# A change to a kernel

A Trainium2 kernel in raw Bass. Each change is traced through the code before it is run; then its result is given, and at the end why.

## The inputs

From the reference program:

~~~python
kernel_name = 'mk_gnn_resnorm_d4_gnn_r8_17ee26'
~~~

The reference program's inputs, by name, type and shape:

~~~text
x: float32 [6250, 64]
src: int32 [200000]
dst: int32 [200000]
edge_attr_32: float32 [200000, 32]
edge_attr_4: float32 [200000, 4]
edge_type_33: int32 [200000]
edge_type_64: int32 [200000]
L0_gnn_w1: float32 [32, 32]
L0_gnn_b1: float32 [32]
L0_gnn_w2: float32 [32, 1024]
L0_gnn_b2: float32 [1024]
L1_gnn_weight: float32 [8, 64, 64]
L1_gnn_w_comp: float32 [64, 8]
L1_gnn_loop_weight: float32 [64, 64]
L1_gnn_bias: float32 [64]
L2_gnn_weight: float32 [64, 64]
L2_gnn_bias: float32 [64]
L3_gnn_relation_emb: float32 [32, 64]
~~~

## The kernel

This version passes the check below. Parts that the changes do not touch are left out, as marked.

~~~python
from contextlib import ExitStack
import concourse.bass as bass
from concourse import mybir
ALU = mybir.AluOpType
ACT = mybir.ActivationFunctionType
F32 = mybir.dt.float32
I32 = mybir.dt.int32
U32 = mybir.dt.uint32
BF16 = mybir.dt.bfloat16
AX = mybir.AxisListType.X
P = 128
N, D, E = 6250, 64, 200000
# ... lines 13 to 15 left out
EP = 125
ET = E // EP
GS = 2 * P
BG = 8
BT = 2 * BG
NG = -(-(E + NC * (GS - 1)) // GS)
NB = -(-NG // BG)
NB += NB % 2
NG = NB * BG
NT = NG * 2
SLOTS = NG * GS
MUL, HID, SH, NBAS, NREL1 = 16, 32, 4, 8, 64
NREL3 = 32
HP = 3 * HID
RA = HP + 16
R_SH, R_SRC, R_LANE, R_COEF = HP, HP + 4, HP + 5, HP + 8
RB = 4
# ... lines 33 to 43 left out
class Chain:
    def __init__(self, eng, sem):
        self.eng, self.sem, self.n = eng, sem, 0
    def step(self, ins):
        self.n += 1
        ins.then_inc(self.sem, 1)
    def sync(self):
        self.eng.wait_ge(self.sem, self.n)
    def do(self, ins):
        self.step(ins)
        self.sync()
    def restart(self):
        self.eng.sem_clear(self.sem)
        self.n = 0
def hold(eng, turn, sem, val):
    eng.wait_ge(sem, val)
    eng.sem_inc(turn, 1)
def alloc(nc, ctx):
    def sb(name, shape, dt=F32):
        return ctx.enter_context(nc.sbuf_tensor(name, shape, dt))
# ... lines 64 to 68 left out
def rank_phase(nc, g, x, src, dst, rec_a, rec_b):
    with ExitStack() as ctx:
        sb, ps, sem = alloc(nc, ctx)
# ... lines 72 to 96 left out
        chain_s = sem("rank_chain")
# ... lines 98 to 118 left out
        def _(sp):
# ... lines 120 to 130 left out
            with sp.Fori(0, m_a) as m:
                sp.dma_start(ra[:, bass.ds(m, 1), :], fill[:, :]).then_inc(filled, 16)
            with sp.Fori(0, m_b) as m:
                sp.dma_start(rb[:, bass.ds(m, 1), :], fill_b[:, :]).then_inc(filled, 16)
# ... lines 135 to 206 left out
def stage_phase(nc, g, type33, stage_b):
    with ExitStack() as ctx:
        sb, _, sem = alloc(nc, ctx)
# ... lines 210 to 213 left out
        loaded, chain_s, packed, stored = (sem("st_" + n) for n in ("loaded", "chain", "packed", "stored"))
# ... lines 215 to 232 left out
def scatter_phase(nc, g, ea_t, ea4, type64, w1, b1, w_comp, rec_a):
    with ExitStack() as ctx:
        sb, ps, sem = alloc(nc, ctx)
        C = 16
# ... lines 237 to 240 left out
        M_ALL = HID + NBAS
# ... lines 242 to 246 left out
        rec = [sb(f"rec{q}", [EP, C, RA]) for q in range(2)]
# ... lines 248 to 261 left out
        chain_s = sem("s_chain")
# ... lines 263 to 268 left out
        turn = sem("s_turn")
        block = ctx.enter_context(nc.Block())
        @block.sync
        def _(sp):
# ... lines 273 to 276 left out
            with sp.Fori(0, NBLK // 2) as it:
                for q in range(2):
                    b = it * 2 + q
                    sp.wait_ge(edges_done, b + 1)
                    sp.dma_start(kinds[q][NREL1:K_ONE, :], ea_t[:, bass.ds(b * W, W)]).then_inc(in_loaded[q], 16)
                    sp.dma_start(t64[q][:, :], type64[:, bass.ds(b * W, W)].broadcast_to([NREL1, W])).then_inc(in_loaded[q], 16)
                    sp.wait_ge(sent[q], it * (16 * C) + 16)
                    sp.dma_start(rec[q][:, :, R_SH:R_SH + SH], ea4[:, bass.ds(b * C, C), :]).then_inc(sh_loaded[q], 16)
        @block.gpsimd
        def _(pool):
            for q in range(2):
                pool.dma_start(scrap[:, q, :], b1).then_inc(sent[q], 16)
            with pool.Fori(0, NBLK // 2) as it:
                for q in range(2):
# ... lines 291 to 294 left out
                    for j in range(C):
                        pool.indirect_dma_start(rec_a[:, :], bass.IndirectOffsetOnAxis(ap=slot[q][:, j:j + 1], axis=0),
                                                rec[q][:, j, :], None).then_inc(sent[q], 16)
# ... lines 298 to 300 left out
        def _(pe):
# ... lines 302 to 307 left out
            with pe.Fori(0, NBLK // 2) as it:
                for q in range(2):
# ... lines 310 to 313 left out
                    for j in range(C):
                        ins = pe.matmul(p_all[q][0:EP, j // 8, (j % 8) * M_ALL:(j % 8 + 1) * M_ALL], kinds[q][:, j * EP:(j + 1) * EP],
                                        w_all[:, :], start=True, stop=True)
                    ins.then_inc(edges_done, 1)
                    hold(pe, turn, hots, b + 1)
                    for k in range(2):
                        for j in range(C):
                            ins = pe.matmul(p_deg[k][:, 0:NC], ohl[:, k, j, :], ohh[:, k, j, :], start=False,
                                            stop=False, skip_group_check=True)
                    ins.then_inc(deg_done, 1)
        @block.scalar
        def _(act):
            act.sem_inc(acted, 4 * SEED)
            with act.Fori(0, NBLK // 2) as it:
                for q in range(2):
# ... lines 329 to 336 left out
                    for h in range(2):
                        act.activation(b4[:, h, :, 0:3 * HID].rearrange("p c (k m) -> p c k m", k=3),
                                       p4[:, h, :, 0:HID].unsqueeze(2).broadcast_to([EP, 8, 3, HID]), ACT.Silu).then_inc(acted, 1)
                    act.activation(r4[:, :, :, R_COEF:RA], p4[:, :, :, HID:M_ALL], ACT.Copy).then_inc(acted, 1)
# ... lines 341 to 400 left out
def bc(ap, shape):
    return ap.broadcast_to(shape)
# ... lines 403 to 407 left out
def norm_phase(nc, g, upd, scale, table, tag, bias=None, relu=False):
    with ExitStack() as ctx:
        sb, ps, sem = alloc(nc, ctx)
# ... lines 411 to 414 left out
        chain_s, var_done, root_done, x_done = both
# ... lines 416 to 418 left out
        def _(dve):
# ... lines 420 to 423 left out
            if bias is not None:
                ch.do(dve.tensor_tensor(upd[:, :, :], upd[:, :, :], bc(bias[:, :].unsqueeze(1), full), ALU.add))
# ... lines 426 to 428 left out
            ch.do(dve.tensor_reduce(stat[:, 0, :], y[:, :, :], AX, ALU.add))
            ch.do(dve.tensor_scalar(stat[:, 0, :], stat[:, 0, :], 1.0 / D, None, ALU.mult))
            ch.do(dve.tensor_tensor(y[:, :, :], y[:, :, :], bc(stat[:, 0, :].unsqueeze(2), full), ALU.subtract))
            ch.do(dve.tensor_tensor(upd[:, :, :], y[:, :, :], y[:, :, :], ALU.mult))
            ch.do(dve.tensor_reduce(stat[:, 1, :], upd[:, :, :], AX, ALU.add))
            ch.do(dve.tensor_scalar(stat[:, 2, :], stat[:, 1, :], 1.0 / D, LN_EPS, ALU.mult, ALU.add))
# ... lines 435 to 437 left out
            ch.do(dve.tensor_tensor(g["x"][:, :, :], y[:, :, :], bc(stat[:, 1, :].unsqueeze(2), full), ALU.mult))
# ... lines 439 to 449 left out
def times_phase(nc, g, src, weight, width, dst, tag, w=None):
    with ExitStack() as ctx:
        sb, ps, sem = alloc(nc, ctx)
        K = 7
        stage = sb("stage" + tag, [P, K, D])
        turned = sb("turned" + tag, [D, 8, P])
# ... lines 456 to 459 left out
        both = shared(g, ("staged", "turn_done", "copied", "out_done", "kept", "t_turn"))
        staged, turn_done, copied, out_done, kept, turn = both
# ... lines 462 to 471 left out
        def _(dve):
            dve.sem_inc(kept, 1)
            with dve.Fori(0, NC // K) as i:
                hold(dve, turn, kept, i + 1)
                dve.tensor_copy(stage[:, :, :], src[:, bass.ds(i * K, K), 0:D]).then_inc(staged, 1)
                hold(dve, turn, out_done, i + 1)
                dve.tensor_copy(dst[:, bass.ds(i * K, K), 0:width],
                                p_out[:, 0:K * width].rearrange("p (k d) -> p k d", d=width)).then_inc(kept, 1)
        @block.tensor
        def _(pe):
            pe.wait_ge(loaded, 16)
            with pe.Fori(0, NC // K) as i:
                hold(pe, turn, staged, i + 1)
                for k in range(K):
                    ins = pe.transpose(p_turn[:, k, :], stage[:, k, :], g["ident"][:, :])
                ins.then_inc(turn_done, 1)
                hold(pe, turn, copied, i + 1)
                for k in range(K):
                    ins = pe.matmul(p_out[:, k * width:(k + 1) * width], turned[:, k, :], w[:, :], start=True, stop=True)
                ins.then_inc(out_done, 1)
        @block.scalar
        def _(act):
            with act.Fori(0, NC // K) as i:
                hold(act, turn, turn_done, i + 1)
                act.activation(turned[:, 0:K, :], p_turn[:, 0:K, :], ACT.Copy).then_inc(copied, 1)
def all_blocks(eng, blocks, body):
    with eng.Fori(0, blocks // 2 - 1) as it:
        for q in range(2):
            body(it * 2 + q, q, it, 2)
    for q in range(2):
        body(blocks - 2 + q, q, blocks // 2 - 1, 1 - q)
def chunks(eng, gmap, word):
    v = eng.value_load(gmap[0:1, bass.ds(word, 1)], min_val=0, max_val=2 ** (CBITS * PACK) - 1)
    regs = [eng.to_reg((v >> (CBITS * f)) & (2 ** CBITS - 1)) for f in range(PACK)]
    return [eng.bass.s_assert_within(eng.snap(r), 0, NC - 1,
                                     skip_runtime_bounds_check_because="the map's entries are made with a minimum with NC - 1")
            for r in regs]
def add_groups(dve, ch, chunk, acc, part):
    for k, c in enumerate(chunk):
        at = acc[:, bass.ds(c, 1), :]
        ch.do(dve.tensor_tensor(at, at, part(k), ALU.add))
def product_phase(nc, g, x, w2, b2, rec_a, stage_b, rec_b, acc):
    with ExitStack() as ctx:
        sb, ps, sem = alloc(nc, ctx)
        COLS = 4 * MUL * MUL
        KH = HID + 1
        SB = ET // BT
        w2s, w_rest = sb("w2s", [KH, COLS]), sb("w_rest", [KH, COLS])
        w_part = [sb(f"w_part{k}", [KH, COLS], BF16) for k in range(3)]
        w_stack = [sb(f"w_stack{k}", [3 * KH, COLS], BF16) for k in range(2)]
        K3 = 3 * HID
        ident_b = sb("l0_ident_b", [P, P], BF16)
        rec = [sb(f"l0_rec{q}", [P, BT, RA]) for q in range(2)]
        idx = [sb(f"l0_idx{q}", [P, BT], U32) for q in range(2)]
        rcb = [sb(f"l0_rcb{q}", [EP, BT, RB]) for q in range(2)]
        hot = [sb(f"l0_hot{q}", [P, BT, P]) for q in range(2)]
        xg = [sb(f"l0_xg{q}", [P, BT, D]) for q in range(2)]
        feat = [sb(f"feat{q}", [P, BT, 6, MUL]) for q in range(2)]
# ... lines 530 to 535 stand in the diff
        p_rad = [ps(f"p_rad{q}", [P, COLS]) for q in range(3)]
        p_sum = ps("l0_sum", [P, BG, D])
# ... lines 538 to 546 stand in the diff
        def _(sp):
            sp.dma_start(w2s[0:HID, :], w2).then_inc(loaded, 16)
            sp.dma_start(w2s[HID:HID + 1, :], b2).then_inc(loaded, 16)
            sp.wait_ge(w_split, 1)
            for k, parts in enumerate(((0, 1, 2), (0, 1, 0))):
                for i, part in enumerate(parts):
                    sp.dma_start(w_stack[k][i * HID:(i + 1) * HID, :], w_part[part][0:HID, :]).then_inc(w_stacked, 16)
                    sp.dma_start(w_stack[k][K3 + i:K3 + i + 1, :], w_part[part][HID:KH, :]).then_inc(w_stacked, 16)
            def load(it, q):
                b = it * 2 + q
                sp.wait_ge(rec_used, b + 1)
                sp.dma_start(rec[q][:, :, :].rearrange("p (n k) r -> p n (k r)", k=2),
                             ra[:, bass.ds(b * BG, BG), :]).then_inc(rec_in[q], 16)
            for q in range(2):
                sp.dma_start(rcb[q][:, :, :], stage_b[:, q * BT:(q + 1) * BT, :]).then_inc(rcb_in[q], 16)
            with sp.Fori(0, SB // 2 - 1) as it:
                for q in range(2):
                    load(it, q)
                    sp.wait_ge(rcb_sent[q], it * (16 * BT) + 16 * BT)
                    sp.dma_start(rcb[q][:, :, :], stage_b[:, bass.ds((it * 2 + (q + 2)) * BT, BT), :]).then_inc(rcb_in[q], 16)
            with sp.Fori(SB // 2 - 1, NB // 2) as it:
                for q in range(2):
                    load(it, q)
# ... lines 570 to 576 stand in the diff
                ch.step(pool.tensor_copy(g["src_a"][:, bass.ds(b * BT, BT)], rec[q][:, :, R_SRC]))
                ch.step(pool.tensor_copy(g["lane_a"][:, bass.ds(b * BT, BT)], rec[q][:, :, R_LANE]))
                ch.sync()
                for j in range(BT):
                    pool.indirect_dma_start(xg[q][:, j, :], None, x[:, :],
# ... lines 582 to 622 stand in the diff
            pe.wait_ge(w_stacked, 12 * 16)
            pe.sem_inc(added, 1)
            pe.sem_inc(rad_done, 5)
            Q = BT // 4
            def turn_quad(b, q, k):
                hold(pe, turn, kept, b * Q + (k + SEED))
                for j in range(4):
                    part = rec[q][:, 4 * k + j, 0:HP].bitcast(BF16)
                    pe.transpose(p_turn[:, j, 0, :],
                                 part[:, 0:3 * HID], ident_b[:, :])
                    ins = pe.transpose(p_turn[:, j, 1, :], part[:, 3 * HID:6 * HID], ident_b[:, :])
                ins.then_inc(turned, 1)
            def tile(b, j):
                hold(pe, turn, tile_done, b * BT + (3 if j == 0 else j if j < 3 else j + 1))
                for i in range(2):
                    for h in range(2):
                        ins = pe.matmul(p_rad[j % 3][:, h * 512:(h + 1) * 512], hid_t[j // 4 % 2][0:K3 + 3 * (1 - i), j % 4, i, :],
                                        w_stack[i][0:K3 + 3 * (1 - i), h * 512:(h + 1) * 512], start=(i == 0), stop=(i == 1))
                ins.then_inc(rad_done, 1)
            def first_tiles(b, q, trip):
                hold(pe, turn, rec_in[q], trip * 16 + 16)
                turn_quad(b, q, 0)
                hold(pe, turn, kept, b * Q + (1 + SEED))
                tile(b, 0)
                turn_quad(b, q, 1)
                tile(b, 1)
                tile(b, 2)
            def body(b, q, it, left):
                for j in range(3, BT):
                    if j % 4 == 0:
                        hold(pe, turn, kept, b * Q + (j // 4 + 1 + SEED))
                    tile(b, j)
                    if j % 4 == 0 and j + 4 < BT:
                        turn_quad(b, q, j // 4 + 1)
                if left:
                    first_tiles(b + 1, 1 - q, it + q)
                hold(pe, turn, msg_done, b + 1)
                hold(pe, turn, added, b + 1)
                for j in range(BT):
                    ins = pe.matmul(p_sum[:, j // 2, :], hot[q][:, j, :], msg[:, j, :], start=(j % 2 == 0), stop=(j % 2 == 1))
                ins.then_inc(sum_done, 1)
            first_tiles(0, 0, 0)
            all_blocks(pe, NB, body)
        @block.vector
        def _(dve):
            ch = Chain(dve, chain_s)
            alpha = (2.0 * MUL) ** -0.5
            ch.step(dve.tensor_copy(ident_b[:, :], g["ident"][:, :]))
            for q in range(2):
                ch.step(dve.memset(hid_t[q][K3:K3 + 3, :, :, :], 1.0))
            ch.step(dve.memset(acc[:, :, :], 0.0))
            dve.wait_ge(loaded, 32)
            ch.step(dve.tensor_scalar(w2s[:, 0:MUL * MUL], w2s[:, 0:MUL * MUL], alpha, None, ALU.mult))
            ch.step(dve.tensor_scalar(w2s[:, MUL * MUL:COLS], w2s[:, MUL * MUL:COLS], alpha * 3.0 ** -0.5, None, ALU.mult))
            ch.sync()
            ch.do(dve.tensor_copy(w_part[0][:, :], w2s[:, :]))
            ch.do(dve.tensor_tensor(w_rest[:, :], w2s[:, :], w_part[0][:, :], ALU.subtract))
            ch.do(dve.tensor_copy(w_part[1][:, :], w_rest[:, :]))
            ch.do(dve.tensor_tensor(w_part[2][:, :], w_rest[:, :], w_part[1][:, :], ALU.subtract))
            dve.sem_inc(w_split, 1)
            ch.restart()
            dve.sem_inc(w_done, 1)
            lane3 = bc(g["row"][:, :].unsqueeze(1), [P, BT, P])
            dve.sem_inc(tile_done, 3)
            dve.sem_inc(rec_used, SEED)
            def hots(q, trip):
                dve.wait_ge(rec_in[q], trip * 16 + 16)
                ch.step(dve.tensor_tensor(hot[q][:, :, :], lane3, bc(rec[q][:, :, R_LANE:R_LANE + 1], [P, BT, P]), ALU.is_equal))
# ... lines 691 to 697 stand in the diff
                                          bc(w[:, 3].unsqueeze(2), [P, MUL, 3, MUL]),
                                          bc(f[:, j, 3:6, :].unsqueeze(1), [P, MUL, 3, MUL]), ALU.mult))
            def reduce(j, behind):
                dve.wait_ge(chain_s, ch.n - behind)
                ch.step(dve.tensor_reduce(red[:, j, :], prod[j % 3][:, :, :], AX, ALU.add))
# ... lines 703 to 708 stand in the diff
                dve.sem_inc(tile_done, 1)
                reduce(0, 2)
                dve.wait_ge(chain_s, ch.n - 1)
# ... lines 712 to 728 stand in the diff
                m1 = msg[:, :, MUL:D].rearrange("p t (w i) -> p t w i", i=3)
                ch.step(dve.tensor_tensor(msg[:, :, 0:MUL], red[:, :, 0:MUL], red[:, :, MUL:2 * MUL], ALU.add))
                ch.do(dve.tensor_tensor(m1, bc(red[:, :, 32:48].unsqueeze(3), [P, BT, MUL, 3]),
                                        bc(sh1.unsqueeze(2), [P, BT, MUL, 3]), ALU.mult))
                dve.sem_inc(rec_used, 1)
                ch.do(dve.tensor_tensor(msg[:, :, MUL:D], msg[:, :, MUL:D], red[:, :, 48:96], ALU.add))
                dve.sem_inc(msg_done, 1)
                if left:
                    hots(1 - q, it + q)
                def add(k):
                    if k == 0:
                        dve.wait_ge(sum_done, b + 1)
                    at = acc[:, bass.ds(chunk[k], 1), :]
                    ch.step(dve.tensor_tensor(at, at, p_sum[:, k:k + 1, :], ALU.add))
                if left:
                    first_tiles(b + 1, 1 - q, add)
                else:
                    for k in range(BG):
                        add(k)
                        ch.sync()
                ch.sync()
                dve.sem_inc(added, 1)
                ch.restart()
            hots(0, 0)
            first_tiles(0, 0)
            ch.sync()
            ch.restart()
            all_blocks(dve, NB, body)
            ch.do(dve.tensor_scalar(g["inv_out"][:, :], g["deg"][1][:, :], 1.0, None, ALU.max))
            ch.do(dve.reciprocal(g["inv_out"][:, :], g["inv_out"][:, :]))
def quad_blocks(eng, blocks, body):
    with eng.Fori(0, blocks // 4 - 1) as it:
        for u in range(4):
            body(it * 4 + u, u, it, 2)
    for u in range(4):
        body(blocks - 4 + u, u, blocks // 4 - 1, 1 if u < 3 else 0)
def relation_phase(nc, g, table, rec_a, z):
    with ExitStack() as ctx:
        sb, ps, sem = alloc(nc, ctx)
        idx = [sb(f"l1_idx{u}", [P, BT], U32) for u in range(4)]
        coef = [sb(f"coef{u}", [P, BT, NBAS]) for u in range(4)]
        hot = [sb(f"l1_hot{q}", [P, BT, P]) for q in range(2)]
        xg = [sb(f"l1_xg{u}", [P, BT, D]) for u in range(4)]
# ... lines 772 to 776 left out
        gathered = [sem(f"l1_gathered{u}") for u in range(4)]
        both = shared(g, ["h_" + n for n in ("row_ready", "coef_ready", "coef_used", "idx_ready", "hot_done", "outer_done", "sum_done",
                                             "turn", "chain", "added")])
        row_ready, coef_ready, coef_used, idx_ready, hot_done, outer_done, sum_done, turn, chain_s, added = both
# ... lines 781 to 784 left out
        def _(sp):
            sp.sem_inc(coef_ready, 4)
            with sp.Fori(0, NB // 4) as it:
                for u in range(4):
                    b = it * 4 + u
                    sp.wait_ge(coef_ready, b + 1)
                    for k in range(2):
                        sp.dma_start(coef[u][:, :, :].rearrange("p (n k) r -> p n k r", k=2)[:, :, k, :],
                                     ra[:, bass.ds(b * BG, BG), k, R_COEF:RA]).then_inc(coef_in[u], 16)
        @block.scalar
        def _(act):
            act.activation(p_row[:, 0:P], g["row"][:, :], ACT.Copy).then_inc(row_ready, 1)
            with act.Fori(0, NB // 4) as it:
                for u in range(4):
# ... lines 799 to 801 left out
                    act.activation(p_coef[u % 2][:, 0:BT * NBAS].rearrange("p (t n) -> p t n", n=NBAS), coef[u][:, :, :], ACT.Copy).then_inc(coef_ready, 1)
        @block.gpsimd
        def _(pool):
            with pool.Fori(0, NB // 4) as it:
                for u in range(4):
                    hold(pool, turn, idx_ready, it * 4 + (u + 1))
                    for j in range(BT):
                        pool.indirect_dma_start(xg[u][:, j, :], None, table[:, :],
                                                bass.IndirectOffsetOnAxis(ap=idx[u][:, j:j + 1], axis=0)).then_inc(gathered[u], 16)
                        if j % 8 == 7:
                            hold(pool, turn, gathered[u], it * (16 * BT) + 16 * (j + 1))
        @block.tensor
        def _(pe):
            pe.sem_inc(sum_done, SEED)
            with pe.Fori(0, NB // 2) as it:
                for q in range(2):
                    b = it * 2 + q
                    hold(pe, turn, hot_done, b + 1)
                    for k in range(BG):
                        hold(pe, turn, outer_done, b * BG + (k + 1))
                        hold(pe, turn, added, b * BG + (k + 1))
                        for j in range(2):
                            ins = pe.matmul(p_sum[k % 4][:, :], hot[q][:, 2 * k + j, :],
                                            outer[k % 3][:, j, :, :].rearrange("p b d -> p (b d)"), start=(j == 0), stop=(j == 1))
                        ins.then_inc(sum_done, 1)
        @block.vector
        def _(dve):
            ch = Chain(dve, chain_s)
# ... lines 830 to 834 left out
            dve.sem_inc(added, 4)
# ... lines 836 to 841 left out
            def body(b, u, it, left):
                chunk = []
                def add(k):
                    dve.wait_ge(sum_done, b * BG + (k + 1 + SEED))
                    at = z[:, bass.ds(chunk[k], 1), :]
                    ch.step(dve.tensor_tensor(at, at, p_sum[k % 4][:, :].unsqueeze(1), ALU.add))
                dve.wait_ge(gathered[u], it * (16 * BT) + 16 * BT)
                dve.wait_ge(coef_ready, b + 5)
                pc = p_coef[u % 2][:, 0:BT * NBAS].rearrange("p (t n) -> p t n", n=NBAS)
                for k in range(BG):
                    two = slice(2 * k, 2 * k + 2)
                    ch.step(dve.tensor_tensor(outer[k % 3][:, :, :, :], bc(pc[:, two, :].unsqueeze(3), [P, 2, NBAS, D]),
                                              bc(xg[u][:, two, :].unsqueeze(2), [P, 2, NBAS, D]), ALU.mult))
                    if k % PACK == 0:
                        chunk.extend(chunks(dve, g["map"][0], b * (BG // PACK) + k // PACK))
                    if k >= 2:
                        dve.wait_ge(chain_s, ch.n - 1)
                        add(k - 2)
                        dve.wait_ge(chain_s, ch.n - 1)
                    else:
                        ch.sync()
                    dve.sem_inc(outer_done, 1)
                    if k >= 3:
                        dve.sem_inc(added, 1)
                ch.sync()
                dve.sem_inc(coef_used, 1)
                if left == 2:
                    dve.tensor_copy(idx[u][:, :], g["src_a"][:, bass.ds((b + 4) * BT, BT)]).then_inc(idx_ready, 1)
                if left:
                    hots((u + 1) % 2, b + 1)
                for k in (BG - 2, BG - 1):
                    ch.sync()
                    add(k)
                ch.sync()
                dve.sem_inc(added, 3)
                ch.restart()
# ... lines 878 to 880 left out
def basis_phase(nc, g, z, wt, acc):
    with ExitStack() as ctx:
        sb, ps, sem = alloc(nc, ctx)
        K = NBAS * D // P
        w = sb("basis_w", [P, K, D])
        stage = sb("b_stage", [P, K, P])
        turned = sb("b_turned", [P, K, P])
        p_turn = ps("b_turn", [P, K, P])
        p_out = ps("b_out", [P, D])
        loaded, staged, turn_done, copied, out_done, kept, turn = (sem("b_" + n) for n in (
# ... lines 891 to 897 left out
        def _(dve):
            dve.sem_inc(kept, 1)
            with dve.Fori(0, NC) as i:
                hold(dve, turn, kept, i + 1)
                dve.tensor_copy(stage[:, :, :].rearrange("p k d -> p (k d)").unsqueeze(1), z[:, bass.ds(i, 1), :]).then_inc(staged, 1)
                hold(dve, turn, out_done, i + 1)
                at = acc[:, bass.ds(i, 1), :]
                dve.tensor_tensor(at, at, p_out[:, :].unsqueeze(1), ALU.add).then_inc(kept, 1)
        @block.tensor
        def _(pe):
            pe.wait_ge(loaded, 16)
            with pe.Fori(0, NC) as i:
                hold(pe, turn, staged, i + 1)
                for k in range(K):
                    ins = pe.transpose(p_turn[:, k, :], stage[:, k, :], g["ident"][:, :])
                ins.then_inc(turn_done, 1)
                hold(pe, turn, copied, i + 1)
                for k in range(K):
                    ins = pe.matmul(p_out[:, :], turned[:, k, :], w[:, k, :], start=(k == 0), stop=(k == K - 1))
                ins.then_inc(out_done, 1)
        @block.scalar
        def _(act):
            with act.Fori(0, NC) as i:
                hold(act, turn, turn_done, i + 1)
                act.activation(turned[:, :, :], p_turn[:, :, :], ACT.Copy).then_inc(copied, 1)
# ... lines 923 to 931 left out
def spread_phase(nc, g, table, acc):
    with ExitStack() as ctx:
        sb, ps, sem = alloc(nc, ctx)
        idx = [sb(f"l2_idx{u}", [P, BT], U32) for u in range(4)]
        hot = [sb(f"l2_hot{q}", [P, BT, P]) for q in range(2)]
        xg = [sb(f"l2_xg{u}", [P, BT, D]) for u in range(4)]
        p_sum = [ps(f"l2_sum{q}", [P, BG, D]) for q in range(2)]
        p_row = ps("l2_row", [P, 512])
        gathered = [sem(f"l2_gathered{u}") for u in range(4)]
        both = shared(g, ["h_" + n for n in ("row_ready", "idx_ready", "hot_done", "sum_done", "added", "turn", "chain")])
        row_ready, idx_ready, hot_done, sum_done, added, turn, chain_s = both
# ... lines 943 to 945 left out
        def _(act):
            act.activation(p_row[:, 0:P], g["row"][:, :], ACT.Copy).then_inc(row_ready, 1)
            for u in range(4):
                act.activation(idx[u][:, :], g["src_a"][:, u * BT:(u + 1) * BT], ACT.Copy).then_inc(idx_ready, 1)
            with act.Fori(0, NB // 4 - 1) as it:
                for u in range(4):
                    b = it * 4 + u
                    hold(act, turn, sum_done, b + 1)
                    act.activation(idx[u][:, :], g["src_a"][:, bass.ds((b + 4) * BT, BT)], ACT.Copy).then_inc(idx_ready, 1)
        @block.gpsimd
        def _(pool):
            with pool.Fori(0, NB // 4) as it:
                for u in range(4):
                    hold(pool, turn, idx_ready, it * 4 + (u + 1))
                    for j in range(BT):
                        pool.indirect_dma_start(xg[u][:, j, :], None, table[:, :],
                                                bass.IndirectOffsetOnAxis(ap=idx[u][:, j:j + 1], axis=0)).then_inc(gathered[u], 16)
                    hold(pool, turn, gathered[u], it * (16 * BT) + 16 * BT)
        @block.tensor
        def _(pe):
            with pe.Fori(0, NB // 4) as it:
                for u in range(4):
# ... lines 968 to 971 left out
                    for j in range(BT):
                        ins = pe.matmul(p_sum[u % 2][:, j // 2, :], hot[u % 2][:, j, :], xg[u][:, j, :], start=(j % 2 == 0),
                                        stop=(j % 2 == 1))
                    ins.then_inc(sum_done, 1)
        @block.vector
        def _(dve):
# ... lines 978 to 980 left out
            dve.sem_inc(added, SEED)
# ... lines 982 to 987 left out
            def body(b, u, it, left):
                if left:
                    hots((u + 1) % 2, b + 1)
                chunk = [c for w in range(BG // PACK) for c in chunks(dve, g["map"][0], b * (BG // PACK) + w)]
                dve.wait_ge(sum_done, b + 1)
                add_groups(dve, ch, chunk, acc, lambda k: p_sum[u % 2][:, k:k + 1, :])
                ch.restart()
                dve.sem_inc(added, 1)
# ... lines 996 to 998 left out
def scale_phase(nc, g, h, table):
    with ExitStack() as ctx:
# ... lines 1001 to 1003 left out
        chain_s, rooted, degreed, h_done = both
# ... lines 1005 to 1024 left out
def in_norm_phase(nc, g):
    with ExitStack() as ctx:
        _, _, sem = alloc(nc, ctx)
        chain_s = sem("in_chain")
# ... lines 1029 to 1043 left out
def load_src_order(nc, g, rec_b, rel_emb, rel_tab, rel_t):
    with ExitStack() as ctx:
        sb, ps, sem = alloc(nc, ctx)
        rec = sb("b_rec", [P, NG, 2, RB])
        sq = sb("rel_sq", [NREL3, D])
        p_rel = ps("p_rel", [D, NREL3])
        rec_in, rel_in = sem("ld_rec_in"), sem("ld_rel_in")
        both = shared(g, ("n_chain", "var_done", "root_done", "x_done"))
        chain_s, squared, rooted, turned = both
# ... lines 1053 to 1055 left out
        def _(sp):
            sp.dma_start(rel_tab[:, 0:D], rel_emb).then_inc(rel_in, 16)
            sp.dma_start(rec[:, :, :, :].rearrange("p n k r -> p n (k r)"),
                         rec_b.rearrange("(n p k) r -> p n (k r)", p=P, k=2)).then_inc(rec_in, 16)
        @block.tensor
        def _(pe):
            pe.wait_ge(rel_in, 16)
            pe.transpose(p_rel[:, :], rel_tab[:, 0:D], g["ident"][0:NREL3, 0:NREL3]).then_inc(turned, 1)
# ... lines 1064 to 1068 left out
        def _(dve):
# ... lines 1070 to 1075 left out
            dve.wait_ge(turned, 1)
            ch.step(dve.tensor_copy(rel_t[:, :], p_rel[:, :]))
            dve.wait_ge(rec_in, 16)
# ... lines 1079 to 1084 left out
def point_phase(nc, g, tab, parts, table, tag):
    with ExitStack() as ctx:
        sb, ps, sem = alloc(nc, ctx)
# ... lines 1088 to 1092 left out
        chain_s, squared, rooted, warped, done = both
# ... lines 1094 to 1125 left out
        def _(act):
# ... lines 1127 to 1130 left out
            act.activation(t[:, 5, :], t[:, 2, :], ACT.Exp, scale=-2.0).then_inc(warped, 1)
# ... lines 1132 to 1136 left out
def rows_phase(nc, g, rel_tab, rel_parts, lane_rel, rows_l, rows_r, list_i, list_e):
    with ExitStack() as ctx:
        sb, ps, sem = alloc(nc, ctx)
# ... lines 1140 to 1147 left out
        turned, chain_s, staged, split = both
# ... lines 1149 to 1151 left out
        def _(pe):
            for k, name in enumerate(("lane_b", "rel_b")):
                for c in range(n):
                    ins = pe.transpose(p_rows[k][:, c, :], g[name][:, c * P:(c + 1) * P], g["ident_b"][:, :])
                ins.then_inc(turned, 1)
        @block.vector
        def _(dve):
# ... lines 1159 to 1170 left out
            for k in range(2):
                dve.wait_ge(turned, k + 1)
# ... lines 1173 to 1187 left out
def hop_phase(nc, g, parts, rel_parts, lane_rel, rows_l, rows_r, list_i, list_e, table, acc, tag):
    with ExitStack() as ctx:
        sb, ps, sem = alloc(nc, ctx)
# ... lines 1191 to 1210 left out
        gathered = [sem(f"h_gathered{q}" + tag) for q in range(2)]
# ... lines 1212 to 1220 left out
        def _(sp):
            def lists(b, q):
                sp.dma_start(idx[q][:, :], list_i[:, bass.ds(b, 1), :].rearrange("p o w -> p (o w)")).then_inc(idx_in[q], 16)
            def edge_ends(b, q):
                sp.dma_start(ends[q][:, :, :].rearrange("p k w -> p (k w)"),
                             list_e[:, bass.ds(b, 1), :, :].rearrange("p o k w -> p (o k w)")).then_inc(ends_in[q], 16)
# ... lines 1227 to 1234 left out
            def body(b, q, it, left):
                if left == 2:
                    hold(sp, turn, tails_read, b + 2)
                    lists(b + 2, q)
                if left:
                    rows(b + 1, 3)
                if left == 2:
                    rows(b + 2, 1)
                    hold(sp, turn, ends_used, b + 2)
                    edge_ends(b + 2, q)
                    rows(b + 2, 2)
                    rows(b + 2, 0)
# ... lines 1247 to 1255 left out
        def _(pool):
            with pool.Fori(0, NW // 2) as it:
                for q in range(2):
                    b = it * 2 + q
                    hold(pool, turn, idx_in[q], it * 16 + 16)
                    for j in range(W):
                        if j % BT == 0:
                            hold(pool, turn, tails_used, b * HU + (j // BT + 1))
                        pool.indirect_dma_start(tg[q][:, j, :], None, table[:, :],
                                                bass.IndirectOffsetOnAxis(ap=idx[q][:, j:j + 1], axis=0)).then_inc(gathered[q], 16)
# ... lines 1266 to 1268 left out
        def _(pe):
            def words(b, u):
                return chunks(pe, g["map"][1], b * (N2 // PACK) + u)
            def pick(b, k, chunk):
# ... lines 1273 to 1281 left out
                for j in range(4):
                    ins = pe.matmul(p_rel[k % 2][:, j, 0:D + 2], rhot_t[u % 3][:, 4 * i + j, :], rel_parts[:, :], start=True, stop=True)
                ins.then_inc(picked, 1)
            def body(b, q, it, left):
                chunk = {}
                for u in range(HU):
                    if left:
                        for w in (u, u + HU):
                            chunk[w] = words(b + 1, w)
                    hold(pe, turn, added, b * HU + (u + 1))
                    hold(pe, turn, relu_done, b * HU + (u + 1))
                    for j in range(u * BT, u * BT + BT):
                        if j % HP8 == 0:
                            hold(pe, turn, edge_hot, b * (2 * HU) + (j // HP8 + 1))
                        ins = pe.matmul(p_sum[u % 2][:, j % BT // 2, :], hot[j // HP8 % 3][:, j % HP8, :], hg[:, j, 0:D],
                                        start=(j % 2 == 0), stop=(j % 2 == 1))
                        if j % HP8 == HP8 - 1:
                            ins.then_inc(sum_done, 1)
                    if left:
                        for k in range(2 * u, 2 * u + 2 if u < HU - 1 else Q):
                            pick(b + 1, k, chunk)
# ... lines 1303 to 1310 left out
        def _(act):
            def quads(b, which):
                for k in which:
                    hold(act, turn, picked, b * Q + (k + 1 + AHEAD))
                    act.activation(rg[:, 4 * k:4 * k + 4, :], p_rel[k % 2][:, :, 0:D + 2], ACT.Copy).then_inc(rel_taken, 1)
                    act.activation(hg[:, 4 * k:4 * k + 4, :], p_head[k % 3][:, :, 0:T_PICK], ACT.Copy).then_inc(taken, 1)
            def relations(u):
                for j in range(u * BT, u * BT + BT):
                    ins = act.activation(rg[:, j, 0:D], rg[:, j, 0:D], ACT.Copy, scale=sc[:, 19, j:j + 1])
                ins.then_inc(scaled, 1)
            def body(b, q, it, left):
                hold(act, turn, asked, b * (5 + HU) + 1)
                act.activation(sc[:, T:T + 2, :], sc[:, NORM:NORM + 2, :], ACT.Tanh).then_inc(told, 1)
                hold(act, turn, asked, b * (5 + HU) + 2)
                act.activation(sc[:, ROOTS:ROOTS + 2, :], sc[:, ROOTS_IN:ROOTS_IN + 2, :], ACT.Sqrt).then_inc(told, 1)
                hold(act, turn, asked, b * (5 + HU) + 3)
                act.activation(sc[:, SUB, :], sc[:, SUB_IN, :], ACT.Sqrt).then_inc(told, 1)
                hold(act, turn, asked, b * (5 + HU) + 4)
                act.activation(sc[:, LOG, :], sc[:, LOG_IN, :], ACT.Ln).then_inc(told, 1)
                hold(act, turn, asked, b * (5 + HU) + 5)
                relations(0)
                relations(1)
                for u in range(HU):
                    z = slice(u * BT, u * BT + BT)
                    hold(act, turn, asked, b * (5 + HU) + (6 + u))
                    act.activation(hg[:, z, 0:D], hg[:, z, 0:D], ACT.Relu).then_inc(relu_done, 1)
                    if u == 0:
                        relations(2)
                    elif left:
                        quads(b + 1, range(2 * u - 2, 2 * u))
                    if u == 1:
                        relations(3)
                if left:
                    quads(b + 1, range(2 * HU - 2, Q))
            act.activation(p_row[:, 0:P], g["row"][:, :], ACT.Copy).then_inc(row_ready, 1)
# ... lines 1346 to 1350 left out
        def _(dve):
# ... lines 1352 to 1357 left out
            dve.sem_inc(added, 2)
# ... lines 1359 to 1372 left out
            def hots(q, b, m):
                z = slice(m * HP8, m * HP8 + HP8)
                if m >= 3:
                    dve.wait_ge(sum_done, b * (2 * HU) + (m - 2))
# ... lines 1377 to 1384 left out
            def tails(q, it):
                dve.wait_ge(gathered[q], it * (16 * W) + 16 * W)
# ... lines 1387 to 1403 left out
            def body(b, q, it, left):
                h, t, r = hg, tg[q], rg
                def op(f):
                    for half in range(2):
# ... lines 1408 to 1416 left out
                        if ch.n > 1:
                            dve.wait_ge(chain_s, ch.n - 1)
# ... lines 1419 to 1538 left out
                def add_unit(u):
                    dve.wait_ge(sum_done, b * (2 * HU) + (2 * u + 2))
                    add_groups(dve, ch, chunk[u * BG:u * BG + BG], acc, lambda k: p_sum[u % 2][:, k:k + 1, :])
                    dve.sem_inc(added, 1)
                for u in range(HU):
# ... lines 1544 to 1552 left out
                    dve.wait_ge(scaled, b * HU + (u + 1))
# ... lines 1554 to 1575 left out
def unit_phase(nc, g, acc, ent, ent_from, ent_to, tab, tag):
    with ExitStack() as ctx:
        sb, ps, sem = alloc(nc, ctx)
        sq = sb("u_sq" + tag, [P, NC, D])
        t = sb("u_t" + tag, [P, 3, NC])
        kept = sem("u_kept" + tag)
        both = shared(g, ("u_chain", "u_squared", "u_rooted", "u_done"))
        chain_s, squared, rooted, done = both
# ... lines 1584 to 1586 left out
        def _(dve):
# ... lines 1588 to 1597 left out
            dve.wait_ge(kept, 16)
# ... lines 1599 to 1602 left out
        def _(sp):
            sp.dma_start(ent[:, :, :], ent_from.rearrange("(c p) d -> p c d", p=P)).then_inc(kept, 16)
            if ent_to is not None:
                sp.wait_ge(done, 1)
                store_nodes(sp, ent_to, ent, D, kept)
                sp.wait_ge(kept, 48)
# ... lines 1609 to 1631 left out
def run(nc, x, src, dst, ea_t, ea4, type33, type64, w1, b1, w2, b2, wt, w_comp, loop_w, bias1, w_l2, bias2, rel_emb, out):
    def dram(name, shape):
        return nc.dram_tensor(name, shape, F32, kind="Internal").ap()
    rec_a, rec_b = dram("rec_a", (SLOTS, RA)), dram("rec_b", (SLOTS, RB))
# ... lines 1636 to 1643 left out
        sb, _, _ = alloc(nc, top)
        g = {"nc": nc, "top": top, "sems": {}, "row": sb("row", [P, P]), "lane": sb("lane", [P, 1]),
             "ident": sb("ident", [P, P]), "inv_out": sb("inv_out", [P, NC]), "map": [None, sb("map1", [1, NG // PACK], I32)]}
        acc = sb("acc_nodes", [P, NC, D])
# ... lines 1648 to 1753 left out
~~~

## The check

Each version is built for the chip and then run in the instruction-level simulator with its race detector on. The run must end, and the outputs must be finite and agree with the reference within bounds. A version can fail by a data race, a semaphore race, a deadlock, NaN or inf, wrong values, a read of memory that it has not written, or a refusal by the build. The simulator fills memory that was never written with NaN and refuses most reads of bytes that still belong to an earlier tile.

## Change 1, to the kernel above

~~~diff
--- before.py
+++ after.py
@@ -530,6 +530,9 @@
         vec = sb("vec", [P, BT, 3 * MUL])
         hid_t = [sb(f"hid_t{q}", [3 * KH, 4, 2, P], BF16) for q in range(2)]
         prod = [sb(f"prod{k}", [P, 96, MUL]) for k in range(3)]
+        HALF = MUL // 2
+        DEALT = 4
+        dealt = sb("prod_dealt", [P, DEALT, 96, MUL])
         red = sb("red", [P, BT, 96])
         msg = sb("msg", [P, BT, D])
         p_turn = ps("l0_turn", [K3, 4, 2, P], BF16)
@@ -538,9 +541,11 @@
         loaded, rec_in = sem("l0_loaded"), [sem(f"rec_in{q}") for q in range(2)]
         gathered = [sem(f"l0_gathered{q}") for q in range(2)]
         rcb_in, rcb_sent = [sem(f"rcb_in{q}") for q in range(2)], [sem(f"rcb_sent{q}") for q in range(2)]
-        turned, kept, rad_done, tile_done, msg_done, sum_done, rec_used, w_done, turn, chain_s, pc, feat_done, w_split, w_stacked, added = (
+        (turned, kept, rad_done, tile_done, msg_done, sum_done, rec_used, w_done, turn, chain_s, pc, feat_done, w_split, w_stacked, added,
+         scaled, dealt_done, halved) = (
             sem("l0_" + n) for n in ("turned", "kept", "rad_done", "tile_done", "msg_done", "sum_done",
-                                     "rec_used", "w_done", "turn", "chain", "pool_chain", "feat_done", "w_split", "w_stacked", "added"))
+                                     "rec_used", "w_done", "turn", "chain", "pool_chain", "feat_done", "w_split", "w_stacked", "added",
+                                     "scaled", "dealt_done", "halved"))
         block = ctx.enter_context(nc.Block())
         ra = rec_a.rearrange("(n p k) r -> p n (k r)", p=P, k=2)
         @block.sync
@@ -570,7 +575,7 @@
         @block.gpsimd
         def _(pool):
             ch = Chain(pool, pc)
-            def one(it, q, scattering):
+            def features(it, q):
                 b = it * 2 + q
                 hold(pool, turn, rec_in[q], it * 16 + 16)
                 ch.step(pool.tensor_copy(idx[q][:, :], rec[q][:, :, R_SRC]))
@@ -582,41 +587,69 @@
                                             bass.IndirectOffsetOnAxis(ap=idx[q][:, j:j + 1], axis=0)).then_inc(gathered[q], 16)
                 hold(pool, turn, gathered[q], it * (16 * BT) + 16 * BT)
                 f, r = feat[q], rec[q]
-                x0 = xg[q][:, :, 0:MUL]
                 x1 = xg[q][:, :, MUL:D].rearrange("p t (u i) -> p t u i", i=3)
-                sh0, sh1 = r[:, :, R_SH:R_SH + 1], r[:, :, R_SH + 1:R_SH + SH]
+                sh1 = r[:, :, R_SH + 1:R_SH + SH]
                 v4 = vec[:, :, :].rearrange("p t (u i) -> p t u i", i=3)
-                ch.step(pool.tensor_tensor(v4, x1, bc(sh1.unsqueeze(2), [P, BT, MUL, 3]), ALU.mult))
-                ch.step(pool.tensor_tensor(f[:, :, 0, :], x0, bc(sh0, [P, BT, MUL]), ALU.mult))
-                ch.step(pool.tensor_copy(f[:, :, 2, :], x0))
-                for i in range(3):
-                    ch.step(pool.tensor_tensor(f[:, :, 3 + i, :], x1[:, :, :, i], bc(sh0, [P, BT, MUL]), ALU.mult))
-                ch.sync()
+                ch.do(pool.tensor_tensor(v4, x1, bc(sh1.unsqueeze(2), [P, BT, MUL, 3]), ALU.mult))
                 ch.do(pool.tensor_tensor(f[:, :, 1, :], v4[:, :, :, 0], v4[:, :, :, 1], ALU.add))
                 ch.do(pool.tensor_tensor(f[:, :, 1, :], f[:, :, 1, :], v4[:, :, :, 2], ALU.add))
                 pool.sem_inc(feat_done, 1)
                 ch.restart()
-                if scattering:
-                    hold(pool, turn, rcb_in[q], it * 16 + 16)
-                    for j in range(BT):
-                        pool.indirect_dma_start(rec_b[:, :], bass.IndirectOffsetOnAxis(ap=rcb[q][:, j, 3:4].bitcast(U32), axis=0),
-                                                rcb[q][:, j, :], None).then_inc(rcb_sent[q], 16)
-            with pool.Fori(0, SB // 2) as it:
-                for q in range(2):
-                    one(it, q, True)
+            def halves(b):
+                hold(pool, turn, dealt_done, b + 1)
+                for k in range(DEALT):
+                    o = dealt[:, k, :, :]
+                    ch.step(pool.tensor_tensor(o[:, :, 0:HALF], o[:, :, 0:HALF], o[:, :, HALF:MUL], ALU.add))
+                ch.sync()
+                pool.sem_inc(halved, 1)
+                ch.restart()
+            def scatters(it, q):
+                hold(pool, turn, rcb_in[q], it * 16 + 16)
+                for j in range(BT):
+                    pool.indirect_dma_start(rec_b[:, :], bass.IndirectOffsetOnAxis(ap=rcb[q][:, j, 3:4].bitcast(U32), axis=0),
+                                            rcb[q][:, j, :], None).then_inc(rcb_sent[q], 16)
+            features(0, 0)
+            scatters(0, 0)
+            with pool.Fori(0, SB // 2 - 1) as it:
+                features(it, 1)
+                halves(it * 2)
+                scatters(it, 1)
+                features(it + 1, 0)
+                halves(it * 2 + 1)
+                scatters(it + 1, 0)
+            features(SB // 2 - 1, 1)
+            halves(SB - 2)
+            scatters(SB // 2 - 1, 1)
             with pool.Fori(SB // 2, NB // 2) as it:
                 for q in range(2):
-                    one(it, q, False)
+                    features(it, q)
+                    halves(it * 2 + (q - 1))
+            halves(NB - 1)
             for q in range(2):
                 pool.wait_ge(rcb_sent[q], 16 * BT * (SB // 2))
         @block.scalar
         def _(act):
             act.sem_inc(kept, SEED)
-            with act.Fori(0, NB) as b:
+            def scaled_features(it, q):
+                hold(act, turn, rec_in[q], it * 16 + 16)
+                hold(act, turn, gathered[q], it * (16 * BT) + 16 * BT)
+                f, r = feat[q], rec[q]
+                x1 = xg[q][:, :, MUL:D].rearrange("p t (u i) -> p t i u", i=3)
+                act.activation(f[:, :, 2, :], xg[q][:, :, 0:MUL], ACT.Copy)
+                for j in range(BT):
+                    sh0 = r[:, j, R_SH:R_SH + 1]
+                    act.activation(f[:, j, 0, :], xg[q][:, j, 0:MUL], ACT.Copy, scale=sh0)
+                    ins = act.activation(f[:, j, 3:6, :], x1[:, j, :, :], ACT.Copy, scale=sh0)
+                ins.then_inc(scaled, 1)
+            def body(b, q, it, left):
                 for k in range(BT // 4):
                     hold(act, turn, turned, b * (BT // 4) + k + 1)
                     hold(act, turn, rad_done, b * BT + 4 * k + 1)
                     act.activation(hid_t[k % 2][0:K3, :, :, :], p_turn[:, :, :, :], ACT.Copy).then_inc(kept, 1)
+                if left:
+                    scaled_features(it + q, 1 - q)
+            scaled_features(0, 0)
+            all_blocks(act, NB, body)
         @block.tensor
         def _(pe):
             pe.wait_ge(w_done, 1)
@@ -691,7 +724,7 @@
             def products(b, q, j):
                 dve.wait_ge(rad_done, b * BT + (j + 1 + 5))
                 w = p_rad[j % 3][:, :].rearrange("p (a w u) -> p a w u", a=4, u=MUL)
-                f, o = feat[q], prod[j % 3]
+                f, o = feat[q], dealt[:, j - 1, :, :] if 1 <= j <= DEALT else prod[j % 3]
                 ch.step(dve.tensor_tensor(o[:, 0:48, :].rearrange("p (a w) u -> p a w u", a=3), w[:, 0:3],
                                           bc(f[:, j, 0:3, :].unsqueeze(2), [P, 3, MUL, MUL]), ALU.mult))
                 ch.step(dve.tensor_tensor(o[:, 48:96, :].rearrange("p (w i) u -> p w i u", i=3),
@@ -703,6 +736,7 @@
             EARLY = BG + 2
             def first_tiles(b, q, add=lambda k: None):
                 dve.wait_ge(feat_done, b + 1)
+                dve.wait_ge(scaled, b + 1)
                 products(b, q, 0)
                 products(b, q, 1)
                 dve.wait_ge(chain_s, ch.n - 2)
@@ -712,17 +746,27 @@
                 dve.sem_inc(tile_done, 1)
                 for j in range(2, EARLY):
                     products(b, q, j)
-                    reduce(j - 1, 2)
-                    dve.wait_ge(chain_s, ch.n - 1)
+                    mark = ch.n
+                    if j - 1 > DEALT:
+                        reduce(j - 1, 2)
+                    else:
+                        dve.wait_ge(chain_s, mark - 2)
+                        add(j - 2)
+                    dve.wait_ge(chain_s, mark)
                     dve.sem_inc(tile_done, 1)
-                    add(j - 2)
+                    if j - 1 > DEALT:
+                        add(j - 2)
+                    elif j - 1 == DEALT:
+                        dve.sem_inc(dealt_done, 1)
             def body(b, q, it, left):
                 for j in range(EARLY, BT):
                     products(b, q, j)
                     reduce(j - 1, 2)
                     dve.wait_ge(chain_s, ch.n - 1)
                     dve.sem_inc(tile_done, 1)
-                reduce(BT - 1, 0)
+                dve.wait_ge(halved, b + 1)
+                ch.step(dve.tensor_reduce(red[:, 1:1 + DEALT, :], dealt[:, :, :, 0:HALF], AX, ALU.add))
+                reduce(BT - 1, 1)
                 chunk = [c for w in range(BG // PACK) for c in chunks(dve, g["map"][0], b * (BG // PACK) + w)]
                 ch.sync()
                 sh1 = rec[q][:, :, R_SH + 1:R_SH + SH]
~~~

### Trace

1. Hunks in order.
- Allocation: adds `dealt` [P, 4, 96, 16] F32, `HALF` = 8 and `DEALT` = 4.
- Semaphores: adds `scaled`, `dealt_done` and `halved`.
- Pool: `one` becomes `features`, `halves` and `scatters`. `feat` planes 0, 2 and 3..5 leave Pool, and the block order is unrolled.
- ACT: `scaled_features` writes those planes. The loop becomes `all_blocks`.
- DVE `products`: tiles 1..4 go to `dealt`.
- DVE `first_tiles`: waits `scaled`, skips the reduces of tiles 1..4, moves `add` and raises `dealt_done`.
- DVE `body`: waits `halved`, then does one reduce into `red[:, 1:5, :]`.

2. Is there SBUF room? `dealt` adds 4·96·16·4 = 24576 B. The printed buffers then sum as follows: w2s and w_rest 8192, w_part 6144, w_stack 4096, ident_b 256, rec 14336, idx 128, rcb 512, hot 16384, xg 8192, feat 12288, vec 3072, hid_t 4096, prod 18432, dealt 24576, red 6144, msg 4096. The total is 130944 B. The whole-program buffers are partly left out. With NC near 49, the relation phase fits z (about 100352 B) plus about 47 KB beside its live globals, so those globals are at most about 65 KB. If the same globals are live here, the sum is about 196 KB, below the roughly 208 KiB usable. PSUM is unchanged.

3. Are the new operands legal? ACT reads `xg[q]` and `rec[q]` in SBUF and writes SBUF. `scale=sh0` is `r[:, j, R_SH:R_SH + 1]`, a [P, 1] operand in F32. `x1[:, j, :, :]` is [P, 3, 16] with steps 1 and 3, matching `f[:, j, 3:6, :]`. Pool touches only SBUF: `o[:, :, 0:HALF]` is [P, 96, 8], with output exactly over in0 and in1 disjoint. The DVE reduce takes [P, 4, 96, 8] over X into [P, 4, 96]. All shapes match.

4. Who writes each plane of `feat`? ACT writes 0, 2 and 3..5, and Pool writes 1 by `ch.do`. Together that is all six. DVE waits for both with `dve.wait_ge(feat_done, b + 1)` and `dve.wait_ge(scaled, b + 1)`. Only the last ACT instruction carries the increment. The Trainium skill's PSUM page calls the ScalarE queue strict FIFO, so the other 32 precede it.

5. Can ACT overwrite `feat` while DVE reads it? For block b+1, ACT waits `rec_in[q]`. That load follows `sp.wait_ge(rec_used, b + 1)` for its own block number. With two `rec` buffers, the load of b+1 must follow `dve.sem_inc(rec_used, 1)` of block b-1, which comes after all products of b-1 have been synced. The same chain protects `xg` and `rec` against ACT: refilling for b+2 needs DVE past block b, and DVE had waited `scaled` for b. The ACT waits on `rec_in` and `gathered` are likewise met before the next increments of those semaphores can start.

6. ACT indices. `body(b, q, it, left)` calls `scaled_features(it + q, 1 - q)`. For b=0 this gives (0,1), block 1. For b=1 it gives (1,0), block 2. For b=NB-2, `left`=1 gives the last block. For NB-1, `left`=0 calls nothing. With the initial call, `scaled` reaches NB.

7. Pool indices. SB = 1600/16 = 100. First trip: features(1), halves(0), scatters(1), features(2), halves(1), scatters(2). Last trip, it=48: features(97), halves(96), scatters(97), features(98), halves(97), scatters(98). After it: features(99), halves(98), scatters(99). The tail at it=50, q=0 does features(100) and halves(2·50-1 = 99), and q=1 does features(101) and halves(100). It ends with halves(NB-1). Every block occurs once, and scatters cover 0..99, matching `16 * BT * (SB // 2)`. `Chain` starts and ends each helper at zero, and each clear follows a sync.

8. Does anything lock? DVE body b waits `halved` b+1. Pool reaches halves(b) only after features(b+1), which needs the load of b+1. SP reaches that load after `rcb_sent` of block b, and scatters(b) precedes features(b+1) on Pool. The load also needs `rec_used` ≥ b+2, so the seed must be 2 for b increments to suffice. A seed of 1 would need block b itself and close a cycle. The definition of `SEED` is left out. `rec` has two buffers, and the seed of `tile_done`, 3, counts the three `p_rad` buffers, so 2 is what the structure suggests. It stays an open point.

9. Does ACT's new wait lock PE? PE first_tiles(b+1) needs `kept` of quad 0 of b+1, behind scaled_features(b+1), behind the gathers of b+1. Those need DVE through `rec_used` of b-1 and Pool through halves(b-1) and scatters(b). `dealt_done` for b-1 comes from first_tiles(b-1), inside body b-2. Its adds need the sum of b-2, and the PE work before that needs only ACT's block b-1. Nothing there needs the sum of b, so every edge points backwards.

10. DVE chain by hand, with adds. Products 0 and 1 give n=4, and reduce(0) gives 5. j=2: n=7, mark=7, wait 5, add(0) gives 8, wait 7. j=3: n=10, wait 8 closes add(0), add(1) gives 11, wait 10. j=4 goes to 14, and j=5 goes to 17 with mark 16. The wait on `mark` at j=4 completed tile 4, so `dealt_done` after j=5 is late enough. j=6: n=19, reduce(5,2) waits 17, covering products 5 and add(3). reduce(5) gives 20, then the wait on 19, then add(4). Adds 0..7 run for j=2..9, each after the previous one's completion, so equal `chunk` targets are safe. Without adds, j=2 has mark 7 and waits 5, then 7, which is also sound.

11. Are the product buffers reused safely? Tile 5 writes `prod[2]` and tile 7 `prod[1]`, whose last readers belong to the previous block and were synced. Tile 6 writes `prod[0]`, and reduce(0) closed at j=2. Tile 8 follows reduce(5), closed by the wait in reduce(6,2). `dealt` is rewritten in first_tiles(b+1), after the `halved` wait and the sync of body b. PE's `tile_done` increments still follow the products' completion.

12. End of body. After j=15 the wait n-1 has completed products 15. The big reduce steps once, and reduce(15,1) waits n-1, which still covers products 15. `ch.sync()` closes both before `msg` reads `red`. Rows 0, 1..4 and 5..15 are all written. Halving then summing 8 gives the same sum of 16 up to rounding.

13. New semaphores: each has one incrementing engine and one waiting engine. `dealt_done` b+2 needs `halved` b+1, and `halved` b+2 needs `dealt_done` b+2. `scaled` b+2 comes after ACT's quads of block b, which need PE tiles released by DVE after its wait for `scaled` b+1. Three more semaphores enter a program whose total is not printed.

14. Weighing: no fault is found in the printed lines. The riskiest new access is ACT's write of `feat[1 - q]` for block b+1 against DVE's reads for b-1, closed by `sp.wait_ge(rec_used, b + 1)` through `rec_in`. Remaining doubt lies in the unseen seed, which would bring a hang, and in space or semaphore totals. The forecast is a pass.

Verdict before the run: it passes the check (chance of passing: 80 in 100).

### Result

The version passed the check. It also gave the right result on a Trainium2 chip.

## Why change 1 passed

A near version failed with a data race:

~~~text
RaceCondition: Single-core race (core 0)
READ(acc_nodes) without proper synchronization with prior op WRITE(acc_nodes) which is DVE instruction #1719, but this READ is only synchronized with DVE instructions through #1718.
Prior Instruction I-3039 : DVE TensorTensor out=[dt.float32@acc_nodes_set:R[DVE_tmp_3044][[3136, 128], [1, 64]]] in=[dt.float32@acc_nodes_set:R[DVE_tmp_3044][[3136, 128], [1, 64]], dt.float32@l0_sum_set:[[512, 128], [1, 64]]] op=AluOpType.add  update:S[l0_chain]++1
[cut]
~~~

From that version to this one:

~~~diff
--- before.py
+++ after.py
@@ -751,4 +751,5 @@
                         reduce(j - 1, 2)
                     else:
+                        dve.wait_ge(chain_s, mark - 2)
                         add(j - 2)
                     dve.wait_ge(chain_s, mark)
~~~

The easiest place to break is the accumulate chain on `acc`, where tiles 1 to 4 lose their separate reduces in `first_tiles`. `add` reads and writes `acc[:, bass.ds(chunk[k], 1), :]`. Two entries of `chunk` are run-time values that may name the same column, so each add must wait for the one before.

Formerly the wait in `reduce(j - 1, 2)`, and the `ch.n - 1` wait after it, both came before `add(j - 2)`. The new branch has no reduce and puts the add ahead of the `mark` wait, so `dve.wait_ge(chain_s, mark - 2)` must supply the order. Counted from the entry to `first_tiles`, add(0) at j=2 is step 8, and the trip ends with a wait for 7. At j=3 the products are steps 9 and 10, `mark` is 10, and the added line waits for 8, closing add(0) before add(1) issues as step 11. The same holds at j=4 (wait 11) and j=5 (wait 14).

The near version lacks that line, so add(1) issues with only step 7 known complete. Its message fits exactly: a DVE add on `acc_nodes` with `l0_sum` input is instruction #1719, and the next read is synchronized only through #1718. The message shows one pair; which k it is stays unstated.

The deciding rule is the race detector's, as the message shows: program order does not order a same-engine read-after-write on DVE, even with the two product instructions between the two adds. The message applies it. The passing version also ran correctly on the chip; the near one was not run there.

The trace in hindsight. The forecast was right. Step 10 decided it: it counts wait 8 closing add(0) before add(1), and states that equal `chunk` targets are safe, which is what the near run tests. No step's conclusion is false, though step 11 calls the `tile_done` increments PE's when DVE makes them and PE waits on them. The final weighing put the greatest risk on `feat` instead. Step 8's value of `SEED` was a guess, and step 5's claim about block b-1 needs the same value without saying so. Step 2's globals and step 13's semaphore total rested on left-out lines. Step 4 takes completion of the other 32 ACT instructions from FIFO queueing alone. The pass settles that the version fits, builds and ends, so no lock arises; the chip run agrees.

To carry over. When a reduce is removed from a chained DVE sequence, list the wait inside it and any wait that an accumulate has been moved ahead of, and check which earlier step each closed. Accumulates on DVE into columns that are chosen at run time and may coincide need the previous accumulate's completion, even though both run on one engine.
